# A change to a kernel

A Trainium2 kernel in raw Bass. Each change is traced through the code before it is run; then its result is given, and at the end why.

## The inputs

The reference program's inputs, by name, type and shape:

~~~text
x: float32 [6250, 512]
src: int32 [100000]
dst: int32 [100000]
node_vec1: float32 [6250, 1]
L0_gnn_W1: float32 [512, 8]
L0_gnn_b1: float32 [8]
L0_gnn_gamma: float32 [8]
L0_gnn_beta: float32 [8]
L0_gnn_W2: float32 [8, 512]
L0_gnn_b2: float32 [512]
L0_ffn_w_gate: float32 [1408, 512]
L0_ffn_w_up: float32 [1408, 512]
L0_ffn_w_down: float32 [512, 1408]
L1_gnn_alpha: float32 []
L1_gnn_W: float32 [512, 512]
L1_gnn_b: float32 [512]
L1_ffn_switch_w: float32 [16, 512]
L1_ffn_switch_b: float32 [16]
L1_ffn_expert_w: float32 [16, 512, 512]
L1_ffn_expert_b: float32 [16, 512]
~~~

## The kernel

This version passes the check below. Parts that the changes do not touch are left out, as marked.

~~~python
import concourse.bass as bass
from concourse import mybir
from contextlib import ExitStack
F32 = mybir.dt.float32
F32R = mybir.dt.float32r
BF16 = mybir.dt.bfloat16
F16 = mybir.dt.float16
I32 = mybir.dt.int32
I16 = mybir.dt.int16
U32 = mybir.dt.uint32
ALU = mybir.AluOpType
ACT = mybir.ActivationFunctionType
AX = mybir.AxisListType.X
ds = bass.ds
P = 128
N = 6250
D = 512
DK = D // P
NT = -(-N // P)
# ... lines 20 to 22 left out
EB = 7
EP = 112
C = EB * EP
U = 20
# ... lines 27 to 31 left out
CX = C + U - 1
BY_U = -(-(1 << 16) // U)
assert all(n * BY_U >> 16 == n // U for n in range(C + 2 * U))
Q = 7
CQ = C // Q
BY_Q = -(-(1 << 16) // Q)
# ... lines 38 to 48 stand in the diff
DX = max(CX, CN * Q)
RING = 4
BY_R = -(-(1 << 16) // RING)
assert all(n * BY_R >> 16 == n // RING for n in range(256))
# ... lines 53 to 55 left out
H = 8
H3 = 3 * H
HX = 32
F = 1408
FB = F // P
NX = 16
CAP = int(1.2 * N / NX)
ET = -(-CAP // P)
XW = D + 4
FIRST = 64
# ... lines 66 to 71 left out
        self.eng, self.sem, self.n, self.i, self.per = eng, sem, 0, None, 0
# ... lines 73 to 77 left out
    def step(self, ins):
        ins.then_inc(self.sem, 1)
        if self.i is None:
            self.n += 1
            self.eng.wait_ge(self.sem, self.n)
        else:
            self.k += 1
            self.eng.wait_ge(self.sem, self.i * self.per + (self.start + self.k))
def bc(ap, shape):
    return ap.to_broadcast(list(shape))
# ... lines 88 to 90 left out
def gather_units(nc, pool, table, srcT, msg, landed, msg_ready, first=0):
# ... lines 92 to 111 left out
def chunk_at(nc, first, b, k, size):
    at = nc.s_assert_within(first + b * U + k, 0, CX - size, skip_runtime_bounds_check_because=
                            "first + units * U <= CX, as block A computes the ranges")
    return ds(at, size)
def build_unit(nc, dve, c0, units, units_done, dstT, first, numbers, rel, onehot, msg, rest, mstage, split, related, ready, used, msg_ready):
    with dve.Fori(0, units) as b:
        n = built(nc, dve, units_done)
        dve.wait_ge(msg_ready, (c0 + (U + VS - 1)) // VS + b * (U // VS))
        dve.wait_ge(used, n + 1)
        at = chunk_at(nc, c0, b, 0, U)
        hi, mid, lo = (mstage[:, :, j * H:(j + 1) * H] for j in range(3))
        nc.vector.tensor_copy(hi, msg[:, at, :]).then_inc(split, 1)
        dve.wait_ge(split, n * 3 + 1)
        nc.vector.tensor_tensor(rest[:], msg[:, at, :], hi, ALU.subtract).then_inc(split, 1)
        dve.wait_ge(split, n * 3 + 2)
        nc.vector.tensor_copy(mid, rest[:]).then_inc(split, 1)
        dve.wait_ge(split, n * 3 + 3)
        nc.vector.tensor_tensor(lo, rest[:], mid, ALU.subtract)
        nc.vector.tensor_scalar(rel, dstT[:, at], first, None, ALU.subtract).then_inc(related, 1)
        dve.wait_ge(related, n + 1)
        full = (P, U // 2, P, 2)
        nc.vector.tensor_tensor(onehot, bc(numbers.unsqueeze(1), full), bc(rel.rearrange("p (g j) -> p g j", j=2).unsqueeze(2), full),
# ... lines 134 to 156 stand in the diff
        n = built(nc, pe, units_done)
# ... lines 158 to 164 stand in the diff
    _, units = tile_range(pe, ranges, t)
    for j in range(COLS):
        nc.tensor.matmul(acc[j * HX:(j + 1) * HX, :], own if j == 0 else zerob[:], identb[:], start=True, stop=False)
    with pe.Fori(0, units):
        n = built(nc, pe, units_done)
        pe.reg_mov(units_done, n + 1)
        pe.wait_ge(ready, n + 1)
# ... lines 172 to 174 left out
        last.then_inc(used, 1)
    for j in range(COLS):
        last = nc.tensor.matmul(acc[j * HX:(j + 1) * HX, :], zerob[:], identb[:], start=False, stop=True)
# ... lines 178 to 182 left out
        for step, j in steps:
# ... lines 184 to 248 left out
        self.gate, self.up, self.low, self.down = gate, up, low, down
        self.prepare = prepare
        self.build, self.sums, self.layer1 = build, sums, layer1
        self.stats, self.scale, self.norm, self.turn = stats, scale, norm, turn
        self.residual, self.stats_rows, self.scale_rows, self.rows = residual, stats_rows, scale_rows, rows
        self.enter, self.leave = enter, leave
def program(nc, x, src, dst, node_vec, W1, b1, gamma, beta, W2, b2, w_gate, w_up, w_down,
            alpha, Wg, bg, switch_w, switch_b, expert_w, expert_b, out):
    with ExitStack() as whole:
        def sb(ctx, name, shape, dt):
            return ctx.enter_context(nc.sbuf_tensor(name, shape, dt))
        def pb(ctx, name, shape, dt):
            return ctx.enter_context(nc.psum_tensor(name, shape, dt))
        stage_sems = []
        def sem(name):
            stage_sems.append(nc.alloc_semaphore(name=name))
            return stage_sems[-1]
# ... lines 266 to 269 left out
        def dram(name, shape, dt):
            return nc.dram_tensor(name, shape, dt, kind="Internal").ap()
# ... lines 272 to 277 stand in the diff
        hid2_rows = dram("hid2_rows", (NT * P, H), F32)
        x2_rows = dram("x2_rows", (NT * P, D), F32)
        xn2_rows = dram("xn2_rows", (NT * P, 2 * D), F16)
        wd_rows = dram("wd_rows", (FB, P, 2, D), F32)
        ident = sb(whole, "ident", [P, P], F32)
        identb = sb(whole, "identb", [P, P], BF16)
        iota = sb(whole, "iota", [P, P], F32)
        srcT = sb(whole, "srcT", [P, C], I32)
        dstT = sb(whole, "dstT", [P, DX], I16)
# ... lines 287 to 292 left out
        zerob = sb(whole, "zerob", [P, HX], BF16)
# ... lines 294 to 296 left out
        firsts = sb(convs, "firsts", [P, NT], F32)
        early_hi = sb(convs, "early_hi", [P, 4 * MC], F32)
        degroot = sb(convs, "degroot", [P, NT], F32)
# ... lines 300 to 306 stand in the diff
            dst_em = sb(ctx, "dst_em", [EP, EB * P], I32)
            src_f = sb(ctx, "src_f", [EP, EB * P], F32)
            dst_f = sb(ctx, "dst_f", [EP, EB * P], F32)
# ... lines 310 to 315 stand in the diff
            hi_b = sb(ctx, "hi_b", [P, C], BF16)
            mm = sb(ctx, "mm", [EP, 2, EB], F32)
            pres = sb(ctx, "pres", [EP, 3, EB, NT], F32)
            cid = sb(ctx, "cid", [EP, 2, EB], F32)
            span = sb(ctx, "span", [EP, 2, NT], F32)
            spanr = sb(ctx, "spanr", [2 * NT, 1], F32)
# ... lines 322 to 328 left out
            var = sb(ctx, "var", [P, 2, G], F32)
            nw = sb(ctx, "nw", [P, G], F32)
            degs = sb(ctx, "degs", [P, NT], F32)
# ... lines 332 to 354 left out
            def _(sp):
                full = (EP - 1) * EB * P
                EA = 96
                lists = ((dst, dst_em, "dst_in"), (src, src_em, "src_in"))
                for lst, em, done in lists:
                    sp.dma_start(em[0:EA, :], lst[0:EA * EB * P].rearrange("(p c) -> p c", p=EA)).then_inc(s[done], 16)
                sp.wait_ge(s["cleared"], 2)
                for lst, em, done in lists:
                    sp.dma_start(em[EA:EP - 1, :], lst[EA * EB * P:full].rearrange("(p c) -> p c", p=EP - 1 - EA)).then_inc(s[done], 16)
                    sp.dma_start(em[EP - 1:EP, 0:E - full], lst[full:E].rearrange("(p c) -> p c", p=1)).then_inc(s[done], 16)
# ... lines 365 to 375 left out
                sp.wait_ge(s["span"], 1)
                sp.dma_start(extremes.rearrange("m (p b) -> p m b", p=EP), mm[:]).then_inc(s["ext_out"], 16)
                sp.wait_ge(s["ranges"], 1)
# ... lines 379 to 385 stand in the diff
            @block.gpsimd
            def _(pool):
                own = Steps(pool, s["pool"])
                own.step(nc.gpsimd.memset(ident[:], 0.0))
                own.step(nc.gpsimd.affine_select(out=ident[:], in_=ident[:], compare_op=ALU.not_equal, fill=1.0,
                                                 base=0, pattern=[[-1, P]], channel_multiplier=1))
# ... lines 392 to 394 left out
                nc.gpsimd.iota(iota[:], [[1, P]], base=0, channel_multiplier=0,
                               allow_small_or_imprecise_dtypes=True)
                nc.gpsimd.iota(cid[:, 0, :], [[1, EB]], base=1, channel_multiplier=EB,
                               allow_small_or_imprecise_dtypes=True)
                nc.gpsimd.iota(cid[:, 1, :], [[-1, EB]], base=1000, channel_multiplier=-EB,
                               allow_small_or_imprecise_dtypes=True)
                nc.gpsimd.iota(firsts[:], [[P, NT]], base=0, channel_multiplier=0, allow_small_or_imprecise_dtypes=True)
                nc.gpsimd.memset(own3[:], 0.0)
                nc.gpsimd.memset(dstT[:, C:DX], FAR).then_inc(s["const"], 1)
                nc.gpsimd.iota(number[:], [[1, P], [0, 2]], base=0, channel_multiplier=0,
                               allow_small_or_imprecise_dtypes=True).then_inc(s["numbers"], 1)
            @block.vector
            def _(dve):
# ... lines 408 to 420 left out
                    dve.sem_inc(s["var"], 1)
# ... lines 422 to 455 left out
                    dve.sem_inc(s["span"], 1)
                def span_rows():
                    dve.wait_ge(s["span_ps"], 1)
                    nc.vector.tensor_reduce(spanr[:], pL[0][0:2 * NT, 0:EP], AX, ALU.max).then_inc(s["spanr"], 1)
                def tile_ranges():
                    dve.wait_ge(s["row_ps"], 1)
# ... lines 462 to 474 left out
                def source_rows():
                    dve.wait_ge(s["src_in"], 48)
                    own.step(nc.vector.tensor_single_scalar(hi_i[:], src_em[:], 7, ALU.arith_shift_right))
                    own.step(nc.vector.tensor_single_scalar(row_i[:], src_em[:], P - 1, ALU.bitwise_and))
                    nc.vector.scalar_tensor_tensor(src_f[:], row_i[:], float(NT), hi_i[:], ALU.mult, ALU.add).then_inc(s["lists_f"], 1)
                def low_ids():
# ... lines 481 to 486 stand in the diff
                dve.wait_ge(s["const"], 1)
                dve.wait_ge(s["cleared"], 2)
# ... lines 489 to 498 left out
                dve.wait_ge(s["numbers"], 1)
# ... lines 500 to 521 left out
                dve.sem_inc(s["degs"], 1)
# ... lines 523 to 527 left out
                dve.sem_inc(s["hid1"], 1)
# ... lines 529 to 563 left out
            def _(pe):
# ... lines 565 to 584 left out
                    nc.tensor.transpose(pL[1][0:1, 0:2 * NT], spanr[:], ident[0:2 * NT, 0:2 * NT]).then_inc(s["row_ps"], 1)
# ... lines 586 to 621 left out
                nc.tensor.matmul(pD[:, 0:NT], identb[:], zeros[:], start=False, stop=True).then_inc(s["hist"], 1)
# ... lines 623 to 625 left out
        wscale = sb(ffn, "wscale", [P, 2 * FB, DK // 2], F32)
        onehot = sb(ffn, "onehot", [P, U, P], BF16)
        mstage = sb(ffn, "mstage", [P, U, H3], BF16)
# ... lines 629 to 638 stand in the diff
            sc = sb(ctx, "sc", [P, 3, FB], F32)
            vec = sb(ctx, "vec", [P, 3, H], F32)
            agg = sb(ctx, "agg", [P, NT, H], F32)
            mean = sb(ctx, "mean", [P, NT], F32)
            var = sb(ctx, "bvar", [P, NT], F32)
# ... lines 644 to 646 left out
            sq = rest[:, 0].rearrange("p (t f) -> p t f", f=H)
            picked = sb(ctx, "picked", [P, 2, U, H], F32)
# ... lines 649 to 662 stand in the diff
            wdraw = sb(weights, "wdraw", [P, FB, P], F32)
            wdq = sb(weights, "wdq", [P, FB, P], F32)
            under_q = sb(weights, "under_q", [P, FB, P], F32)
            wdT = sb(weights, "wdT", [P, 2, FB, P], F32R)
            weights.close()
            onehots = [onehot, sb(ctx, "onehot_b", [P, U, P], BF16)]
            mstages = [mstage, sb(ctx, "mstage_b", [P, U, H3], BF16)]
            ext = sb(ctx, "ext", [1, 2, C], F32)
            ur = sb(ctx, "ur", [1, 3, CN], F32)
# ... lines 672 to 691 stand in the diff
                    w = (w_gate, w_up)[q % 2]
                    sp.dma_start(wraw[:, q % 2, :, :].rearrange("p a b -> p (a b)"), w[q // 2 * P:(q // 2 + 1) * P, :]).then_inc(w_in[q % 2], 16)
                def down(i):
                    if i > 0:
                        sp.wait_ge(s["d_wq"], i)
                    sp.dma_start(wdraw[:].rearrange("p a b -> p (a b)"), w_down[i * P:(i + 1) * P, :]).then_inc(wd_in, 16)
                def keep(i):
                    sp.wait_ge(s["d_lo"], (i + 1) * 3)
# ... lines 700 to 706 stand in the diff
                down(0)
# ... lines 708 to 722 stand in the diff
                sp.dma_start(ext[0:1, :, :], extremes.rearrange("(a m) c -> a m c", a=1)).then_inc(s["ext_in"], 16)
                sp.dma_start(tr[0:1, 0, :], lasts).then_inc(s["ext_in"], 16)
                sp.wait_ge(s["hid2"], 1)
                sp.dma_start(hid2_rows.rearrange("(p t) f -> p t f", t=NT), hid[:]).then_inc(s["stored"], 16)
                sp.wait_ge(s["stored"], 16)
            @block.gpsimd
# ... lines 729 to 734 stand in the diff
                gather_units(nc, pool, hid1_rows, srcT, msg, landed, s["msg"], 4 * M // V)
                pool.sem_inc(s["msg"], U // VS)
            @block.vector
            def _(dve):
                own = Steps(dve, s["dve"])
                def quantize(w, q, n):
                    full = (P, n, P)
                    scale, over, under = (sc[:, j, 0:n] for j in range(3))
# ... lines 743 to 749 left out
                def wide(q):
                    j, at = q % 2, q // 2 + q % 2 * FB
                    dve.wait_ge(w_in[j], (q // 2 + 1) * 16)
                    quantize(wraw[:, j], [wq[:, j], under_q[:, 0:DK]], DK)
                    even, odd = (sc[:, 0, 0:DK].rearrange("p (e b) -> p e b", b=2)[:, :, b] for b in range(2))
# ... lines 755 to 761 left out
                def wide_rest(q):
                    j, at = q % 2, q // 2 + q % 2 * FB
                    dve.wait_ge(s["hi"], q + 1)
                    nc.vector.tensor_tensor(wgu_lo[:, at], pW[:, j].rearrange("p (e b) c -> p e b c", b=2)[:, :, 1, :],
                                            wgu_hi[:, at].rearrange("p (e b) c -> p e b c", b=2)[:, :, 1, :].bitcast(F32),
                                            ALU.subtract).then_inc(s["lo_done"], 1)
                def down(i):
                    dve.wait_ge(wd_in, (i + 1) * 16)
                    quantize(wdraw[:], [wdq[:], under_q[:]], FB)
                    nc.vector.tensor_tensor(wdq[:], wdq[:], bc(sc[:, 0, 0:FB].unsqueeze(2), (P, FB, P)), ALU.mult).then_inc(s["d_wq"], 1)
                    dve.wait_ge(s["d_wq"], i + 1)
                def down_rest(i, m):
                    g = slice(4 * m, min(4 * m + 4, FB))
# ... lines 775 to 795 stand in the diff
                    if m == 0:
                        dve.wait_ge(s["reduced"], (q + 1) * MB)
                    if q > 0 or m > 0:
                        dve.wait_ge(s["picked"], q * 4 + m)
# ... lines 800 to 805 left out
                    if m == 3:
                        last = nc.vector.tensor_tensor(part[2], prest[:], part[1], ALU.subtract)
                    last.then_inc(s["picked"], 1)
# ... lines 809 to 834 stand in the diff
                        if kind == "down" and back == 0:
                            down(i)
                for m in range(4):
# ... lines 838 to 843 stand in the diff
                lists = ext[0:1].rearrange("a m (u q) -> a m u q", q=Q)
                own.step(nc.vector.tensor_reduce(u[0][:, 0:CQ], lists[:, 0], AX, ALU.min))
                own.step(nc.vector.tensor_reduce(u[1][:, 0:CQ], lists[:, 1], AX, ALU.max))
# ... lines 847 to 867 left out
                a, b = scan(nc, own, v, 2, 3, NT, ALU.max)
                own.step(nc.vector.tensor_add(v[4], v[a], tile))
# ... lines 870 to 876 stand in the diff
                    dve.wait_ge(s["agg"], t + 1)
# ... lines 878 to 885 stand in the diff
                        tile(h * 2 + (j + 1), 1 - j)
                        reduce(h * 2 + j, j)
# ... lines 888 to 890 left out
                full = (P, NT, H)
# ... lines 892 to 904 left out
                nc.vector.memset(sig[:], 0.0).then_inc(s["var"], 1)
# ... lines 906 to 919 left out
            def _(act):
                def wide(q):
                    act.wait_ge(s["ps"], q + 1)
                    nc.scalar.copy(wgu_hi[:, q // 2 + q % 2 * FB].rearrange("p a c -> p (a c)"),
                                   pW[:, q % 2].rearrange("p a c -> p (a c)")).then_inc(s["hi"], 1)
                def down(i, m):
                    if i > 0 and m == 0:
                        act.wait_ge(s["d_out"], i * 32)
                    g = slice(4 * m, min(4 * m + 4, FB))
# ... lines 929 to 975 stand in the diff
                    if q >= 2:
                        pe.wait_ge(s["lo_done"], q - 1)
# ... lines 978 to 980 left out
                def down(i, m):
                    if m == 0:
                        pe.wait_ge(s["d_wq"], i + 1)
                        pe.wait_ge(s["lo_done"], 2 * FB)
                    if i > 0 or m == 2:
                        pe.wait_ge(s["d_lo"], i * 3 + (1 if m == 2 else 0))
# ... lines 987 to 1014 stand in the diff
                        tile(h * 2 + j, j)
                tile(NT - 1, 0)
        next_stage()
        s = {n: sem("c_" + n) for n in (
# ... lines 1019 to 1021 left out
        landed = [sem(f"c_landed{h}") for h in range(2)]
        lo_in = [sem(f"c_lo_in{j}") for j in range(LR)]
        x_in = [sem(f"c_x_in{k}") for k in range(G)]
        x2_out = [sem(f"c_x2_out{k}") for k in range(G)]
        row_out = [sem(f"c_row_out{j}") for j in range(2)]
        wd_in = [sem(f"c_wd_in{j}") for j in range(2)]
        with ExitStack() as ctx:
            msg = sb(ctx, "msg_c", [P, CX, H], F32)
# ... lines 1030 to 1035 left out
            far = sb(ctx, "far_c", [P, 2, 4 * P], BF16)
            lo8 = sb(ctx, "lo8_c", [P, LR, 4 * P], BF16)
            los = sb(ctx, "los_c", [P, 2, 2, 4 * P], BF16)
            masked = sb(ctx, "masked_c", [P, 4, H, HT], F32)
# ... lines 1040 to 1092 left out
                pool.sem_inc(s["msg"], U // VS)
# ... lines 1094 to 1099 left out
                def low(g):
                    if g >= LR:
                        sp.wait_ge(s["ohs"], g - LR + 1)
                    sp.dma_start(lo8[:, g % LR, :], lo_rows[g * 4:g * 4 + 4, :].rearrange("c q -> (c q)").partition_broadcast(P)).then_inc(lo_in[g % LR], 16)
# ... lines 1104 to 1142 left out
                pe.sem_inc(s["down"], 2)
                def products(g):
                    pe.wait_ge(s["ohs"], g + 1)
                    if g >= 2:
                        pe.wait_ge(s["masked"], g - 1)
                    for k in range(4):
                        into = acc4[g % 2 * 2 + k // 2][:, k % 2 * H * HT:(k % 2 + 1) * H * HT]
                        for b in range(2):
                            for j in range(3):
                                last = nc.tensor.matmul(into, los[:, g % 2, b, k * P:(k + 1) * P], parts[:, j, b].rearrange("p f h -> p (f h)"),
                                                        start=(b == 0 and j == 0), stop=(b == 1 and j == 2))
                    last.then_inc(s["prod"], 1)
# ... lines 1155 to 1206 left out
                def down(i, g, f):
                    step = steps_before(i, g, f)
                    slot = (g * FB + f) % 2
                    if f == 0:
                        wait_alone(pe, s["x2"], i * G + GROUPS[g][0] + 1, s["fence_pe"])
                    wait_alone(pe, wd_in[slot], (i * FB + ((g * FB + f) // 2 + 1)) * 16, s["fence_pe"])
                    wait_alone(pe, s["h_lo"], step + 2, s["fence_pe"])
                    for j in range(len(GROUPS[g])):
                        h_hi, h_lo = (hT[:, slot, m, j * P:(j + 1) * P] for m in range(2))
                        for m, (h, w) in enumerate(((h_hi, 0), (h_hi, 1), (h_lo, 0))):
                            last = nc.tensor.matmul(acc4[j][:], h, wd[:, slot, w, :], start=(f == 0 and m == 0),
                                                    stop=(f == FB - 1 and m == 2))
                    last.then_inc(s["down"], 1)
# ... lines 1220 to 1222 left out
                def low(g):
                    act.wait_ge(lo_in[g % LR], (g // LR + 1) * 16)
                    if g > 0:
                        act.wait_ge(s["ohs"], g)
                    for k in range(2):
                        last = nc.scalar.activation(far[:, k, :], lo8[:, g % LR, :], ACT.Abs, bias=lanes[:, k:k + 1])
                    last.then_inc(s["far"], 1)
                    act.wait_ge(s["far"], g + 1)
                    if g >= 2:
                        act.wait_ge(s["prod"], g - 1)
                    for k in range(2):
                        last = nc.scalar.activation(los[:, g % 2, k, :], far[:, k, :], ACT.Relu, bias=lanes[:, 2:3], scale=-1.0)
                    last.then_inc(s["ohs"], 1)
# ... lines 1236 to 1308 left out
                def select(g):
                    dve.wait_ge(s["prod"], g + 1)
                    if g > 0:
                        dve.wait_ge(s["reduced"], g)
                    for k in range(4):
                        last = nc.vector.scalar_tensor_tensor(
                            masked[:, k], bc(iota[:, 0:HT].unsqueeze(1), (P, H, HT)), early_hi[:, 4 * g + k:4 * g + k + 1],
                            acc4[g % 2 * 2 + k // 2][:, k % 2 * H * HT:(k % 2 + 1) * H * HT].rearrange("p (f h) -> p f h", h=HT),
                            ALU.is_equal, ALU.mult)
                    last.then_inc(s["masked"], 1)
                    dve.wait_ge(s["masked"], g + 1)
                    nc.vector.tensor_reduce(msg[:, 4 * g:4 * g + 4, :].rearrange("p c f -> p (c f)"),
                                            masked[:].rearrange("p c f h -> p (c f) h"), AX, ALU.add).then_inc(s["reduced"], 1)
# ... lines 1322 to 1324 left out
                dve.sem_inc(s["parts"], 1)
# ... lines 1326 to 1328 left out
                dve.sem_inc(s["msg"], 4 * MC // VS)
# ... lines 1330 to 1333 left out
                def build(i, k, j):
                    T = i * G + k
                    before_tile(dve, "agg", i, k, 3)
                    nc.vector.tensor_copy(own_rows[:, j, :], own3[:, ds(T, 1), :].rearrange("p a b -> p (a b)")).then_inc(s["own_rows"], 1)
                    build_unit(nc, dve, *at_tile.pop(), units_done, dstT, first_id[:], numbers, rel, pairs, msg, mrest, mstage, s["split"], s["related"], s["onehot"], s["used"], s["msg"])
                    own.step(nc.vector.tensor_scalar_add(first_id[:], first_id[:], float(P)))
# ... lines 1340 to 1390 left out
                def low(i, g, f):
                    step, n, slot = steps_before(i, g, f), len(GROUPS[g]) * P, (g * FB + f) % 2
                    dve.wait_ge(s["hmul"], step + 2)
                    dve.wait_ge(s["h_hi"], step + 1)
                    nc.vector.tensor_tensor(hT[:, slot, 1, 0:n], sil[:, 0:n], hT[:, slot, 0, 0:n].bitcast(F32),
                                            ALU.subtract).then_inc(s["h_lo"], 1)
# ... lines 1397 to 1444 left out
            be = sb(ctx, "be", [P, 2, D], F32)
# ... lines 1446 to 1480 left out
            base = sb(ctx, "base", [P, G + 1, NX], F32)
# ... lines 1482 to 2042 left out
                    dve.sem_inc(s["var"], 1)
# ... lines 2044 to 2063 left out
                    dve.sem_inc(s["onehot"], 1)
# ... lines 2065 to 2178 left out
    parts = [out3[:, 0:NT, j * H:(j + 1) * H] for j in range(3)]
# ... lines 2180 to 2204 left out
~~~

## The check

Each version is built for the chip and then run in the instruction-level simulator with its race detector on. The run must end, and the outputs must be finite and agree with the reference within bounds. A version can fail by a data race, a semaphore race, a deadlock, NaN or inf, wrong values, a read of memory that it has not written, or a refusal by the build. The simulator fills memory that was never written with NaN and refuses most reads of bytes that still belong to an earlier tile.

## Change 1, to the kernel above

~~~diff
--- before.py
+++ after.py
@@ -38,11 +38,17 @@
 assert CQ * Q == C and all(n * BY_Q >> 16 == n // Q for n in range(C))
 BY_T = -(-(1 << 17) // NT)
 assert all(n * BY_T >> 17 == n // NT for n in range(NT * P)) and (NT * P - 1) * BY_T < 1 << 24
-M = 80
+M = 110
 MB = 5
+MW = 3
+MD = 10
+AHEAD = 3
 LR = 4
+LB = 6
+OUTSIDE = -2.0 ** 122
 HT = -(-NT // 2)
 assert 4 * M * P <= E and 4 * M % V == 0 and M % MB == 0 and 4 * MB == U
+assert (HT - 1) * -OUTSIDE < 2.0 ** 127
 MC = 8
 assert 4 * MC % V == 0 and MC <= M
 CN = CQ + NT + 1
@@ -134,23 +140,26 @@
                                 ALU.is_equal).then_inc(ready, 1)
         dve.reg_mov(units_done, n + 1)
         dve.wait_ge(ready, n + 1)
-def build(nc, dve, b, c0, t, firsts, dstT, ids, onehot, msg, mstage, ready, msg_ready):
+def build(nc, dve, b, n, c0, t, firsts, dstT, numbers, rel, pairs, msg, mstage, related, ready, msg_ready):
     dve.wait_ge(msg_ready, (c0 + (U + VS - 1)) // VS + b * (U // VS))
     at = chunk_at(nc, c0, b, 0, U)
+    nc.vector.tensor_scalar(rel, dstT[:, at], firsts[:, ds(t, 1)], None, ALU.subtract).then_inc(related, 1)
     nc.vector.tensor_copy(mstage[:], msg[:, at, :])
-    nc.vector.scalar_tensor_tensor(onehot[:], bc(ids.unsqueeze(1), (P, U, P)), firsts[:, ds(t, 1)],
-                                   bc(dstT[:, at].unsqueeze(2), (P, U, P)), ALU.add, ALU.is_equal).then_inc(ready, 1)
-def build_units_beside(nc, dve, t, units_done, free, ended, ranges, firsts, dstT, ids, onehot, msg, mstage, ready, used, msg_ready):
+    dve.wait_ge(related, n + 1)
+    full = (P, U // 2, P, 2)
+    nc.vector.tensor_tensor(pairs, bc(numbers.unsqueeze(1), full), bc(rel.rearrange("p (g j) -> p g j", j=2).unsqueeze(2), full),
+                            ALU.is_equal).then_inc(ready, 1)
+def build_units_beside(nc, dve, t, units_done, free, ended, ranges, firsts, dstT, numbers, rel, pairs, msg, mstage, related, ready, used, msg_ready):
     c0, units = tile_range(dve, ranges, t)
     with dve.Fori(0, units) as b:
         n = built(nc, dve, units_done)
         dve.wait_ge(used, nc.s_assert_within(dve.snap(free), 1, NT * (CU + 1) + 1, skip_runtime_bounds_check_because="units of the tiles, plus one"))
-        build(nc, dve, b, c0, t, firsts, dstT, ids, onehot, msg, mstage, ready, msg_ready)
+        build(nc, dve, b, n, c0, t, firsts, dstT, numbers, rel, pairs, msg, mstage, related, ready, msg_ready)
         dve.reg_mov(units_done, n + 1)
         dve.reg_mov(free, n + 2)
     dve.reg_mov(free, built(nc, dve, ended) + 1)
     dve.reg_mov(ended, built(nc, dve, units_done))
-def sum_rows(nc, pe, t, units_done, ranges, mstage, identb, zerob, acc, onehot, ready, used):
+def sum_rows(nc, pe, t, units_done, ranges, mstage, identb, zerob, acc, pairs, ready, used):
     _, units = tile_range(pe, ranges, t)
     nc.tensor.matmul(acc, identb[:], zerob[:, 0:H3], start=True, stop=False)
     with pe.Fori(0, units):
@@ -158,7 +167,7 @@
         pe.reg_mov(units_done, n + 1)
         pe.wait_ge(ready, n + 1)
         for k in range(U):
-            last = nc.tensor.matmul(acc, onehot[:, k, :], mstage[:, k, :], start=False, stop=False)
+            last = nc.tensor.matmul(acc, pairs[:, k // 2, :, k % 2], mstage[:, k, :], start=False, stop=False)
         last.then_inc(used, 1)
     return nc.tensor.matmul(acc, identb[:], zerob[:, 0:H3], start=False, stop=True)
 def sum_columns(nc, pe, t, units_done, ranges, own, mstage, identb, zerob, acc, onehot, ready, used):
@@ -272,6 +281,7 @@
         whole.enter_context(nc.allow_non_contiguous_dma(reason="small vectors and tables"))
         extremes = dram("extremes", (2, C), F32)
         lo_rows = dram("lo_rows", (C, P), BF16)
+        hi_rows = dram("hi_rows", (C, P), BF16)
         lasts = dram("lasts", (1, NT), F32)
         x3_rows = dram("x3_rows", (NT * P, XW), F32)
         hid1_rows = dram("hid1_rows", (NT * P, H3), BF16)
@@ -300,7 +310,7 @@
         s = {n: sem("a_" + n) for n in (
             "ext_out const cleared src_in dst_in w1_in stats xn xT_ps xT h_ps h_used "
             "dve lists_f lists_ps lists_used lo_hi ol oh hist_used hist "
-            "span var std degs degs_std span_ps spanr row_ps ranges lows numbers pool hid1 stored ".split())}
+            "span var std degs degs_std span_ps spanr row_ps ranges lows highs numbers pool hid1 stored ".split())}
         x_in = [[sem(f"a_x_in{j}_{k}") for k in range(G)] for j in range(2)]
         with ExitStack() as ctx:
             src_em = sb(ctx, "src_em", [EP, EB * P], I32)
@@ -310,6 +320,7 @@
             hi_i = sb(ctx, "hi_i", [EP, EB * P], I32)
             row_i = sb(ctx, "row_i", [EP, EB * P], I32)
             low_b = sb(ctx, "low_b", [EP, EB * P], BF16)
+            high_b = sb(ctx, "high_b", [EP, EB * P], BF16)
             hi_f = sb(ctx, "hi_f", [EP, EB, P], F32)
             lohi_i = sb(ctx, "lohi_i", [P, 3, C], I32)
             lo_b = sb(ctx, "lo_b", [P, C], BF16)
@@ -379,7 +390,9 @@
                 sp.dma_start(lasts, row[0:1, 0, :]).then_inc(s["ext_out"], 16)
                 sp.wait_ge(s["lows"], 1)
                 sp.dma_start(lo_rows.rearrange("(p c) q -> p (c q)", p=EP), low_b[:]).then_inc(s["ext_out"], 16)
-                sp.wait_ge(s["ext_out"], 48)
+                sp.wait_ge(s["highs"], 1)
+                sp.dma_start(hi_rows.rearrange("(p c) q -> p (c q)", p=EP), high_b[:]).then_inc(s["ext_out"], 16)
+                sp.wait_ge(s["ext_out"], 64)
                 sp.wait_ge(s["hid1"], 1)
                 sp.dma_start(hid1_rows.rearrange("(p t) f -> p t f", t=NT), packed[:]).then_inc(s["stored"], 16)
                 sp.wait_ge(s["stored"], 16)
@@ -481,6 +494,9 @@
                     own.step(nc.vector.tensor_single_scalar(hi_i[:], src_em[:], 2 * P - 1, ALU.bitwise_and))
                     own.step(nc.vector.tensor_copy(low_b[:], hi_i[:]))
                     dve.sem_inc(s["lows"], 1)
+                    own.step(nc.vector.tensor_single_scalar(hi_i[:], src_em[:], 8, ALU.arith_shift_right))
+                    own.step(nc.vector.tensor_copy(high_b[:], hi_i[:]))
+                    dve.sem_inc(s["highs"], 1)
                 first = {1: extreme_tiles, 2: lambda: turned_list(2), 3: lambda: turned_list(3), 4: spans, 6: span_rows, 7: tile_ranges}
                 nc.vector.memset(dst_em[96:EP, :], FAR).then_inc(s["cleared"], 1)
                 nc.vector.memset(src_em[96:EP, :], 0).then_inc(s["cleared"], 1)
@@ -629,10 +645,11 @@
         next_stage()
         s = {n: sem("b_" + n) for n in (
             "numbered lanes ext_in fence small_in wq ps hi lo_done dve msg onehot used agg agg_used var std hid2 stored "
-            "tail picked d_wq d_ps d_hi d_lo d_out ohs prod masked reduced parts far".split())}
+            "tail picked d_wq d_ps d_hi d_lo d_out evens odds blanked besides prod reduced parts far numbers related".split())}
         w_in = [sem(f"b_w_in{j}") for j in range(2)]
         wd_in = sem("b_wd_in")
-        lo_in = [sem(f"b_lo_in{j}") for j in range(LR)]
+        lo_in = [sem(f"b_lo_in{j}") for j in range(LB)]
+        hi_in = [sem(f"b_hi_in{j}") for j in range(LB)]
         landed = [sem(f"b_landed{h}") for h in range(2)]
         with ExitStack() as ctx:
             msg = sb(ctx, "msg_b", [P, CX, H3], BF16)
@@ -649,14 +666,18 @@
             prest = sb(ctx, "prest", [P, U, H], F32)
             sig = sb(ctx, "bsig", [P, 1], F32)
             number = sb(ctx, "number", [1, CN], F32)
-            lanes = sb(ctx, "lanes", [P, 3], F32)
-            far = sb(ctx, "far", [P, 2, 4 * P], BF16)
-            lo8 = sb(ctx, "lo8", [P, LR, 4 * P], BF16)
-            los = sb(ctx, "los", [P, 2, 2, 4 * P], BF16)
-            masked = sb(ctx, "masked", [P, 4, H, HT], F32)
+            lanes = sb(ctx, "lanes", [P, 4], F32)
+            far = sb(ctx, "far", [P, 4 * P], BF16)
+            lo8 = sb(ctx, "lo8", [P, LB, 4 * P], BF16)
+            hi8 = sb(ctx, "hi8", [HT, LB, 4 * P], BF16)
+            los = sb(ctx, "los", [P, AHEAD, 2, 4 * P], BF16)
+            beside = sb(ctx, "beside", [HT, AHEAD, 4 * P], BF16)
+            outside = sb(ctx, "outside", [HT, H, HT], BF16)
             parts = sb(ctx, "parts", [P, 3, 2, H, HT], BF16)
-            hiT = sb(ctx, "hiT", [P, 4 * M], F32)
-            hi8 = sb(ctx, "hi8", [P, 4 * M], I32)
+            hiT = sb(ctx, "hiT", [P, 4 * MC], F32)
+            hi_i = sb(ctx, "hi_i_b", [P, 4 * MC], I32)
+            numbers = sb(ctx, "numbers_b", [P, P, 2], BF16)[:]
+            rels = sb(ctx, "rels", [P, 2, U], BF16)
             weights = ExitStack()
             wraw = sb(weights, "wraw", [P, 2, DK, P], F32)
             wq = sb(weights, "wq", [P, 2, DK, P], F32)
@@ -672,20 +693,27 @@
             tr = sb(ctx, "tr", [1, 6, NT], F32)
             ti = sb(ctx, "ti", [1, 2, NT], I32)
             pW = pb(ctx, "pW", [P, 2, DK, P], F32)
-            pG = [pb(ctx, f"pG{j}", [P, 512], F32) for j in range(4)]
-            ids = pb(ctx, "ids_b", [P, 512], F32)[:, 0:P]
+            pG = [pb(ctx, f"pG{j}", [P, 2, 512], F32) for j in range(AHEAD)]
+            pairs = [o[:].rearrange("p u n -> p (u n)").rearrange("p (g n j) -> p g n j", n=P, j=2) for o in onehots]
             block = ctx.enter_context(nc.Block())
-            def piece_at(g):
-                if g < 4 * FB:
-                    return ("wide", g // 2) if g % 2 == 0 else None
-                i, r = divmod(g - (4 * FB + 1), 4)
-                return ("down", i) if r == 0 and 0 <= i < DK else None
+            def piece_at(g, back):
+                g -= back
+                if g < 0:
+                    return None, 0
+                if g < MW * 2 * FB:
+                    return ("wide", g // MW) if g % MW == 0 else (None, 0)
+                i, r = divmod(g - (MW * 2 * FB + 1), MD)
+                return ("down", i) if r == 0 and 0 <= i < DK else (None, 0)
+            assert MW * 2 * FB + 1 + MD * (DK - 1) + 3 < M
             @block.sync
             def _(sp):
                 def low(g):
-                    if g >= LR:
-                        sp.wait_ge(s["ohs"], g - LR + 1)
-                    sp.dma_start(lo8[:, g % LR, :], lo_rows[g * 4:g * 4 + 4, :].rearrange("c q -> (c q)").partition_broadcast(P)).then_inc(lo_in[g % LR], 16)
+                    if g >= LB:
+                        sp.wait_ge(s["evens"], g - LB + 1)
+                        sp.wait_ge(s["odds"], g - LB + 1)
+                        sp.wait_ge(s["besides"], g - LB + 1)
+                    sp.dma_start(lo8[:, g % LB, :], lo_rows[g * 4:g * 4 + 4, :].rearrange("c q -> (c q)").partition_broadcast(P)).then_inc(lo_in[g % LB], 16)
+                    sp.dma_start(hi8[:, g % LB, :], hi_rows[g * 4:g * 4 + 4, :].rearrange("c q -> (c q)").partition_broadcast(HT)).then_inc(hi_in[g % LB], 16)
                 def wide(q):
                     if q >= 2:
                         sp.wait_ge(s["wq"], q - 1)
@@ -700,7 +728,7 @@
                     for j in range(2):
                         sp.dma_start(wd_rows[:, :, j, i * P:(i + 1) * P].rearrange("b f o -> f b o"),
                                      wdT[:, j, :, :].bitcast(F32)).then_inc(s["d_out"], 16)
-                for g in range(LR):
+                for g in range(LB):
                     low(g)
                 wide(0)
                 wide(1)
@@ -708,15 +736,15 @@
                 for j, v in enumerate((b1, gamma, beta)):
                     sp.dma_start(vec[:, j, :], v.partition_broadcast(P)).then_inc(s["small_in"], 16)
                 for g in range(M):
-                    if g + LR < M:
-                        low(g + LR)
-                    for back in (0, 2):
-                        kind, i = piece_at(g - back) or (None, 0) if g >= back else (None, 0)
+                    if g + LB < M:
+                        low(g + LB)
+                    for back in (0, 3):
+                        kind, i = piece_at(g, back)
                         if back == 0 and kind == "wide" and i + 2 < 2 * FB:
                             wide(i + 2)
                         if back == 0 and kind == "down" and i + 1 < DK:
                             down(i + 1)
-                        if back == 2 and kind == "down":
+                        if back == 3 and kind == "down":
                             keep(i)
                 sp.wait_ge(s["d_out"], DK * 32)
                 sp.wait_ge(s["lo_done"], 2 * FB)
@@ -729,6 +757,12 @@
             def _(pool):
                 nc.gpsimd.memset(lanes[:, 2:3], 1.0).then_inc(s["lanes"], 1)
                 nc.gpsimd.iota(lanes[:, 0:2], [[-P, 2]], base=0, channel_multiplier=-1, allow_small_or_imprecise_dtypes=True).then_inc(s["lanes"], 1)
+                nc.gpsimd.iota(lanes[:, 3:4], [[0, 1]], base=P, channel_multiplier=1, allow_small_or_imprecise_dtypes=True).then_inc(s["lanes"], 1)
+                nc.gpsimd.memset(outside[:], 0.0).then_inc(s["blanked"], 1)
+                pool.wait_ge(s["blanked"], 1)
+                nc.gpsimd.affine_select(out=outside[:], in_=outside[:], compare_op=ALU.not_equal, fill=OUTSIDE, base=0,
+                                        pattern=[[0, H], [1, HT]], channel_multiplier=-1).then_inc(s["numbers"], 1)
+                nc.gpsimd.iota(numbers, [[1, P], [0, 2]], base=0, channel_multiplier=0, allow_small_or_imprecise_dtypes=True).then_inc(s["numbers"], 1)
                 nc.gpsimd.iota(number[:], [[1, CN]], base=0, channel_multiplier=0, allow_small_or_imprecise_dtypes=True).then_inc(s["numbered"], 1)
                 nc.gpsimd.memset(msg[:, C:CX, :], 0.0).then_inc(s["tail"], 1)
                 pool.wait_ge(s["tail"], 1)
@@ -775,21 +809,18 @@
                     dve.wait_ge(s["d_hi"], i * 3 + m + 1)
                     nc.vector.tensor_tensor(wdT[:, 1, g, :], pW[:, m % 2, 0:g.stop - g.start, :],
                                             wdT[:, 0, g, :].bitcast(F32), ALU.subtract).then_inc(s["d_lo"], 1)
-                def select(g):
+                def odd(g):
+                    dve.wait_ge(lo_in[g % LB], (g // LB + 1) * 16)
+                    if g >= AHEAD:
+                        dve.wait_ge(s["prod"], g - AHEAD + 1)
+                    nc.vector.tensor_scalar(los[:, g % AHEAD, 1, :], lo8[:, g % LB, :], lanes[:, 3:4], None, ALU.is_equal).then_inc(s["odds"], 1)
+                def pick(g):
                     dve.wait_ge(s["prod"], g + 1)
-                    if g > 0:
-                        dve.wait_ge(s["reduced"], g)
-                    for k in range(4):
-                        last = nc.vector.scalar_tensor_tensor(
-                            masked[:, k], bc(iota[:, 0:HT].unsqueeze(1), (P, H, HT)), hiT[:, 4 * g + k:4 * g + k + 1],
-                            pG[g % 2 * 2 + k // 2][:, k % 2 * H * HT:(k % 2 + 1) * H * HT].rearrange("p (f h) -> p f h", h=HT),
-                            ALU.is_equal, ALU.mult)
-                    last.then_inc(s["masked"], 1)
-                    dve.wait_ge(s["masked"], g + 1)
                     if g >= 2 * MB and g % MB == 0:
                         dve.wait_ge(s["picked"], (g // MB - 1) * 4 - 2)
-                    nc.vector.tensor_reduce(picked[:, g // MB % 2, 4 * (g % MB):4 * (g % MB) + 4, :].rearrange("p c f -> p (c f)"),
-                                            masked[:].rearrange("p c f h -> p (c f) h"), AX, ALU.add).then_inc(s["reduced"], 1)
+                    nc.vector.tensor_reduce(picked[:, g // MB % 2, 4 * (g % MB):4 * (g % MB) + 4, :].rearrange("p (b c) f -> p b (c f)", b=2),
+                                            pG[g % AHEAD][:, :, 0:2 * H * HT].rearrange("p b (c h) -> p b c h", h=HT),
+                                            AX, ALU.max).then_inc(s["reduced"], 1)
                 def split_picked(q, m):
                     value = picked[:, q % 2]
                     part = [msg[:, q * U:(q + 1) * U, j * H:(j + 1) * H] for j in range(3)]
@@ -809,26 +840,24 @@
                 for j in range(3):
                     own.step(nc.vector.tensor_copy(parts[:, j].rearrange("p k f h -> p h k f"),
                                                    own3[:, :, j * H:(j + 1) * H].rearrange("p (h k) f -> p h k f", k=2)))
-                own.step(nc.vector.tensor_scalar_mul(hi8[:], srcT[:, 0:4 * M], float(BY_T)))
-                own.step(nc.vector.tensor_single_scalar(hi8[:], hi8[:], 17, ALU.arith_shift_right))
-                own.step(nc.vector.scalar_tensor_tensor(hiT[:], hi8[:], -float(NT), srcT[:, 0:4 * M], ALU.mult, ALU.add))
-                own.step(nc.vector.tensor_copy(hi8[:], hiT[:]))
-                own.step(nc.vector.tensor_single_scalar(hi8[:], hi8[:], 1, ALU.arith_shift_right))
-                own.step(nc.vector.tensor_copy(hiT[:], hi8[:]))
-                nc.vector.tensor_copy(early_hi[:], hi8[:, 0:4 * MC])
                 dve.sem_inc(s["parts"], 1)
+                dve.wait_ge(s["lanes"], 3)
+                for g in range(AHEAD):
+                    odd(g)
                 for g in range(M):
-                    select(g)
+                    pick(g)
+                    if g + AHEAD < M:
+                        odd(g + AHEAD)
                     if g >= MB and g % MB < 4:
                         split_picked(g // MB - 1, g % MB)
-                    for back in (2, 1, 0):
-                        kind, i = piece_at(g - back) or (None, 0) if g >= back else (None, 0)
-                        if kind == "wide" and back == 1:
+                    for back in (3, 2, 0):
+                        kind, i = piece_at(g, back)
+                        if kind == "wide" and back == 2:
                             wide_rest(i)
-                        if kind == "down" and back == 1:
+                        if kind == "down" and back == 2:
                             down_rest(i, 0)
                             down_rest(i, 1)
-                        if kind == "down" and back == 2:
+                        if kind == "down" and back == 3:
                             down_rest(i, 2)
                         if kind == "wide" and back == 0:
                             wide(i)
@@ -838,6 +867,12 @@
                     split_picked(M // MB - 1, m)
                 dve.wait_ge(s["picked"], M // MB * 4)
                 dve.sem_inc(s["msg"], 4 * M // VS)
+                own.step(nc.vector.tensor_scalar_mul(hi_i[:], srcT[:, 0:4 * MC], float(BY_T)))
+                own.step(nc.vector.tensor_single_scalar(hi_i[:], hi_i[:], 17, ALU.arith_shift_right))
+                own.step(nc.vector.scalar_tensor_tensor(hiT[:], hi_i[:], -float(NT), srcT[:, 0:4 * MC], ALU.mult, ALU.add))
+                own.step(nc.vector.tensor_copy(hi_i[:], hiT[:]))
+                own.step(nc.vector.tensor_single_scalar(hi_i[:], hi_i[:], 1, ALU.arith_shift_right))
+                own.step(nc.vector.tensor_copy(early_hi[:], hi_i[:]))
                 dve.wait_ge(s["ext_in"], 32)
                 u = [ur[0:1, j, :] for j in range(3)]
                 own.step(nc.vector.memset(ur[:], 1.0))
@@ -870,7 +905,7 @@
                 own.step(nc.vector.tensor_scalar_add(v[5], v[4], 1.0))
                 own.step(nc.vector.tensor_sub(v[5][:, 1:NT], v[4][:, 1:NT], v[4][:, 0:NT - 1]))
                 own.step(nc.vector.tensor_copy(counts[:], v[5]))
-                own.step(nc.vector.tensor_copy(ids, iota[:]))
+                dve.wait_ge(s["numbers"], 2)
                 units_done, free, ended = (tally(dve, n) for n in ("units_done", "free", "ended"))
                 dve.reg_mov(free, 1)
                 def reduce(t, j):
@@ -878,8 +913,8 @@
                     nc.vector.tensor_reduce(agg[:, ds(t, 1), :].rearrange("p a b -> p (a b)"),
                                             pW[:, j, 0, 0:H3].rearrange("p (a f) -> p f a", f=H), AX, ALU.add).then_inc(s["agg_used"], 1)
                 def tile(t, j):
-                    build_units_beside(nc, dve, t, units_done, free, ended, ranges, firsts, dstT, ids, onehots[j], msg, mstages[j],
-                                       s["onehot"], s["used"], s["msg"])
+                    build_units_beside(nc, dve, t, units_done, free, ended, ranges, firsts, dstT, numbers, rels[:, j, :], pairs[j], msg, mstages[j],
+                                       s["related"], s["onehot"], s["used"], s["msg"])
                 tile(0, 0)
                 with dve.Fori(0, NT // 2) as h:
                     for j in range(2):
@@ -929,47 +964,48 @@
                     act.wait_ge(s["d_ps"], i * 3 + m + 1)
                     nc.scalar.copy(wdT[:, 0, g, :], pW[:, m % 2, 0:g.stop - g.start, :]).then_inc(s["d_hi"], 1)
                 def low(g):
-                    act.wait_ge(lo_in[g % LR], (g // LR + 1) * 16)
+                    act.wait_ge(lo_in[g % LB], (g // LB + 1) * 16)
                     if g > 0:
-                        act.wait_ge(s["ohs"], g)
-                    for k in range(2):
-                        last = nc.scalar.activation(far[:, k, :], lo8[:, g % LR, :], ACT.Abs, bias=lanes[:, k:k + 1])
-                    last.then_inc(s["far"], 1)
+                        act.wait_ge(s["evens"], g)
+                    nc.scalar.activation(far[:], lo8[:, g % LB, :], ACT.Abs, bias=lanes[:, 0:1]).then_inc(s["far"], 1)
+                    if g >= AHEAD:
+                        act.wait_ge(s["prod"], g - AHEAD + 1)
+                    act.wait_ge(hi_in[g % LB], (g // LB + 1) * 16)
+                    nc.scalar.activation(beside[:, g % AHEAD, :], hi8[:, g % LB, :], ACT.Abs, bias=lanes[0:HT, 0:1]).then_inc(s["besides"], 1)
                     act.wait_ge(s["far"], g + 1)
-                    if g >= 2:
-                        act.wait_ge(s["prod"], g - 1)
-                    for k in range(2):
-                        last = nc.scalar.activation(los[:, g % 2, k, :], far[:, k, :], ACT.Relu, bias=lanes[:, 2:3], scale=-1.0)
-                    last.then_inc(s["ohs"], 1)
-                act.wait_ge(s["lanes"], 2)
-                low(0)
-                low(1)
+                    nc.scalar.activation(los[:, g % AHEAD, 0, :], far[:], ACT.Relu, bias=lanes[:, 2:3], scale=-1.0).then_inc(s["evens"], 1)
+                act.wait_ge(s["lanes"], 3)
+                for g in range(AHEAD):
+                    low(g)
                 for g in range(M):
-                    if g + 2 < M:
-                        low(g + 2)
-                    for back in (1, 0):
-                        kind, i = piece_at(g - back) or (None, 0) if g >= back else (None, 0)
+                    for back in (2, 1):
+                        kind, i = piece_at(g, back)
+                        if kind == "down" and back == 2:
+                            down(i, 2)
                         if kind == "down" and back == 1:
-                            down(i, 2)
-                        if kind == "down" and back == 0:
                             down(i, 0)
                             down(i, 1)
-                        if kind == "wide" and back == 0:
+                        if kind == "wide" and back == 1:
                             wide(i)
+                    if g + AHEAD < M:
+                        low(g + AHEAD)
                 act.wait_ge(s["var"], 1)
                 nc.scalar.activation(rstd[:], var[:], ACT.Sqrt).then_inc(s["std"], 1)
             @block.tensor
             def _(pe):
                 def products(g):
-                    pe.wait_ge(s["ohs"], g + 1)
-                    if g >= 2:
-                        pe.wait_ge(s["masked"], g - 1)
+                    pe.wait_ge(s["besides"], g + 1)
+                    pe.wait_ge(s["evens"], g + 1)
+                    pe.wait_ge(s["odds"], g + 1)
+                    if g >= AHEAD:
+                        pe.wait_ge(s["reduced"], g - AHEAD + 1)
                     for k in range(4):
-                        into = pG[g % 2 * 2 + k // 2][:, k % 2 * H * HT:(k % 2 + 1) * H * HT]
+                        into = pG[g % AHEAD][:, k // 2, k % 2 * H * HT:(k % 2 + 1) * H * HT]
+                        nc.tensor.matmul(into, beside[:, g % AHEAD, k * P:(k + 1) * P], outside[:].rearrange("p f h -> p (f h)"), start=True, stop=False)
                         for b in range(2):
                             for j in range(3):
-                                last = nc.tensor.matmul(into, los[:, g % 2, b, k * P:(k + 1) * P], parts[:, j, b].rearrange("p f h -> p (f h)"),
-                                                        start=(b == 0 and j == 0), stop=(b == 1 and j == 2))
+                                last = nc.tensor.matmul(into, los[:, g % AHEAD, b, k * P:(k + 1) * P], parts[:, j, b].rearrange("p f h -> p (f h)"),
+                                                        start=False, stop=(b == 1 and j == 2))
                     last.then_inc(s["prod"], 1)
                 def wide(q):
                     pe.wait_ge(s["wq"], q + 1)
@@ -987,28 +1023,29 @@
                     for k in range(4 * m, min(4 * m + 4, FB)):
                         last = nc.tensor.transpose(pW[:, m % 2, k - 4 * m, :], wdq[:, k, :], ident[:])
                     last.then_inc(s["d_ps"], 1)
+                pe.wait_ge(s["numbers"], 1)
                 pe.wait_ge(s["parts"], 1)
-                products(0)
-                products(1)
+                for g in range(AHEAD):
+                    products(g)
                 for g in range(M):
-                    for back in (1, 0):
-                        kind, i = piece_at(g - back) or (None, 0) if g >= back else (None, 0)
+                    for back in (2, 1):
+                        kind, i = piece_at(g, back)
+                        if kind == "down" and back == 2:
+                            down(i, 2)
                         if kind == "down" and back == 1:
-                            down(i, 2)
-                        if kind == "down" and back == 0:
                             down(i, 0)
                             down(i, 1)
-                        if kind == "wide" and back == 0:
+                        if kind == "wide" and back == 1:
                             wide(i)
-                    if g + 2 < M:
-                        products(g + 2)
+                    if g + AHEAD < M:
+                        products(g + AHEAD)
                 pe.wait_ge(s["d_lo"], DK * 3)
                 pe.sem_inc(s["used"], 1)
                 pe.sem_inc(s["agg_used"], 2)
                 units_done = tally(pe, "units_done")
                 def tile(t, j):
                     pe.wait_ge(s["agg_used"], t + 1)
-                    sum_rows(nc, pe, t, units_done, ranges, mstages[j], identb, zerob, pW[:, j, 0, 0:H3], onehots[j],
+                    sum_rows(nc, pe, t, units_done, ranges, mstages[j], identb, zerob, pW[:, j, 0, 0:H3], pairs[j],
                              s["onehot"], s["used"]).then_inc(s["agg"], 1)
                 with pe.Fori(0, NT // 2) as h:
                     for j in range(2):
~~~

### Trace

1. The hunks in order.
 - Constants: M 80→110; new MW=3, MD=10, AHEAD=3, LB=6, OUTSIDE.
 - `build`, `build_units_beside`: `numbers`, `rel`, `pairs` and `related` replace `ids` and `onehot`; in `sum_rows`, `pairs` replaces `onehot`.
 - New DRAM `hi_rows`, SBUF `high_b`, semaphore `highs`; `ext_out` wait 48→64; `low_ids` grows by two steps.
 - Stage B semaphores `evens odds blanked besides numbers related`, `hi_in`; `ohs` and `masked` go.
 - Stage B SBUF: `far`, `lo8`, `los` resized; `hi8`, `beside`, `outside`, `numbers`, `rels` new. PSUM: `pG` becomes three two-bank tensors, `ids` goes.
 - Loops on SP, Pool, DVE, ACT and PE retimed; `early_hi` moves after the picks.

2. Constants. HT=25, and 24·2^122 < 2^127 holds. 110 % 5 = 0. The assert `4 * M % V == 0` needs V to divide 440; V, VS and the body of `gather_units` are left out, so 440 against them stays unproved. Pieces: wide at g=0,3,…,63, down at 67, 77, 87, 97; 66+1+30+3=100 < 110. At g=66, divmod(-1,10) gives r=9, so no piece.

3. Stage A. Is `hi_i` overwritten while `low_b` is still copied? `own.step` waits after each instruction, so no. `ext_out` receives extremes, lasts, lo and hi, 4·16=64, and SP waits for 64 before stage B reads `hi_rows`.

4. Is the selection arithmetic right? `parts` splits node tile t as (h k), so node = 256h+128k+p; the low byte is 128k+p and src>>8 = h, at most 24. `affine_select` keeps 0.0 where h-p≠0 and fills OUTSIDE on h=p, the form that makes `ident`. `beside[p,q]` = |hi_q - p|, since lane 0 is -p. The first matmul therefore leaves OUTSIDE·|hi_q-h|: zero at the right h, at most -2^122 elsewhere and always finite. The six part products add the value, and max returns it. Even one-hot is relu(1-|lo-p|); odd compares lo with lane 3 = 128+p. Both hold.

5. PSUM. `pW` is 4096 B, two banks; three `pG` of 4096 B are six; together eight of eight. One output uses 200 columns, with two groups per bank (0:200, 200:400). Does the second `start=True` damage the first group? The Trainium skill's PSUM page says that it clears bits over the bank, not data; k=0 has finished all seven matmuls before k=1 starts, so its sums stay. The K=25 matmul and the K=128 ones share row group 0, and the TensorE page has matmuls complete in program order. `pick` reads [P,2,16,25] and writes [P,2,16], chunk index b·2+c matching k.

6. Slots. `products(3)` reuses `pG[0]` after `reduced`≥1, that is after `pick(0)`. `odd(3)` and `low(3)` rewrite `los` and `beside` slot 0 after `prod`≥1. `far` has one slot: `low(g)` waits `evens`≥g, so the previous Relu has read it. SP's `low(6)` waits `evens`, `odds` and `besides`≥1, and the Relu comes after the Abs that read `lo8`, so all readers of slot 0 are covered. One transfer per slot is in flight on each `lo_in` or `hi_in`.

7. Can the engines wait in a circle? First trips: PE issues products 0..2 after ACT `low` 0..2 and DVE `odd` 0..2. DVE g=0: `pick(0)`, `odd(3)`, `wide(0)` (wq=1). PE g=1: `wide(0)` needs wq≥1, given at DVE g=0. ACT g=1: `wide(0)` needs ps≥1. DVE g=2: `wide_rest(0)` needs hi≥1, from ACT g=1. PE g=7: `wide(2)` needs lo_done≥1, from DVE g=2. In general PE at g needs DVE picks and odds of trip g, while DVE `pick(g)` needs PE trip g-3. No circle.
 Down i=1 at 77: DVE `down` at 77; PE and ACT m=0,1 at 78, ACT first waiting d_out≥32, which SP's keep(0) at 70 issues; DVE rests 0,1 at 79; PE m=2 at 79 waits d_lo≥4, from DVE 79, whose pick needs products issued at PE 76. DVE rest 2 at 80, SP keep at 80. SP at 80 waits DVE 80, which needs low ids up to 83, issued at SP trip 77. Last: g=109 has no piece and no further products; SP ends with d_out≥128.

8. Is `picked` overwritten early? At g=10, slot 0 is reused with the wait picked≥2, and the splits of q=0 were issued at g=5..8. The last split, q=21, fills msg chunks 420..439, and then `msg` rises by 440//VS.

9. Pool increments. PE waits `numbers`≥1, and both the `affine_select` and the following iota increment it. Could the iota count first? The GPSIMD page says completion requires all eight cores, and each core starts N+1 only after its share of N, so the first count belongs to `affine_select`. `blanked` separates the memset from the in-place select. DVE waits `numbers`≥2 and `lanes`≥3; ACT waits `lanes`≥3.

10. `build`. `rel` is bf16: ids 0..127 are exact, and a rounded larger or negative difference never falls into 0..127. RAW: `related`≥n+1, one increment per unit. WAR on `rels[:, j]`: within a tile, unit n+1 waits used≥n+2, so PE has consumed unit n, hence its compare finished. Across tiles, `free` demands that tile t-2, the last user of slot j, is consumed. The pair layout (10,128,2) fills 2560 elements, and PE reads `pairs[:, k // 2, :, k % 2]` at step 2 with the same indexing. The `ready` increment sits after the `mstage` copy on the in-order DVE.

11. `early_hi` is computed from `srcT` with stepped waits, in `hi_i` and `hiT` allocated outside the closed `weights` space; stage C reads it later. `ext` still waits for d_out and lo_done before reusing the weights' bytes.

12. SBUF growth in stage B: far -1024, lo8 +2048, hi8 +6144, los +2048, beside +3072, outside +400, masked -3200, hiT and old hi8 -2304, numbers 512, rels 80, lanes 4; about 7780 B. Stage A gains 1792 B. The totals cannot be formed because many allocations are left out.

13. Weighing. No printed line gives a race, a circle or a wrong number. Left open are a refusal over space or over V, and the unseen counting of `gather_units` when it starts at 440/V. The riskiest new access is the overwrite of a `pG` pair by `products(g)`, closed by `pe.wait_ge(s["reduced"], g - AHEAD + 1)`. The forecast is a pass.

Verdict before the run: it passes the check (chance of passing: 81 in 100).

### Result

The version passed the check. It also gave the right result on a Trainium2 chip.

## Why change 1 passed

A near version failed with a semaphore race:

~~~text
SemaphoreRace: Activation (I-6091) increments semaphore 128:b_outside from 1 to 2 and is not ordered after Pool (I-3146)'s wait for it >= 1, which can be met by Pool (I-3142) (incremented it to 1) and also by this update: on hardware the wait may pass after either.
~~~

From that version to this one:

~~~diff
--- before.py
+++ after.py
@@ -646,5 +646,5 @@
         s = {n: sem("b_" + n) for n in (
             "numbered lanes ext_in fence small_in wq ps hi lo_done dve msg onehot used agg agg_used var std hid2 stored "
-            "tail picked d_wq d_ps d_hi d_lo d_out evens odds outside prod reduced parts far numbers related".split())}
+            "tail picked d_wq d_ps d_hi d_lo d_out evens odds blanked besides prod reduced parts far numbers related".split())}
         w_in = [sem(f"b_w_in{j}") for j in range(2)]
         wd_in = sem("b_wd_in")
@@ -712,5 +712,5 @@
                         sp.wait_ge(s["evens"], g - LB + 1)
                         sp.wait_ge(s["odds"], g - LB + 1)
-                        sp.wait_ge(s["outside"], g - LB + 2)
+                        sp.wait_ge(s["besides"], g - LB + 1)
                     sp.dma_start(lo8[:, g % LB, :], lo_rows[g * 4:g * 4 + 4, :].rearrange("c q -> (c q)").partition_broadcast(P)).then_inc(lo_in[g % LB], 16)
                     sp.dma_start(hi8[:, g % LB, :], hi_rows[g * 4:g * 4 + 4, :].rearrange("c q -> (c q)").partition_broadcast(HT)).then_inc(hi_in[g % LB], 16)
@@ -759,6 +759,6 @@
                 nc.gpsimd.iota(lanes[:, 0:2], [[-P, 2]], base=0, channel_multiplier=-1, allow_small_or_imprecise_dtypes=True).then_inc(s["lanes"], 1)
                 nc.gpsimd.iota(lanes[:, 3:4], [[0, 1]], base=P, channel_multiplier=1, allow_small_or_imprecise_dtypes=True).then_inc(s["lanes"], 1)
-                nc.gpsimd.memset(outside[:], 0.0).then_inc(s["outside"], 1)
-                pool.wait_ge(s["outside"], 1)
+                nc.gpsimd.memset(outside[:], 0.0).then_inc(s["blanked"], 1)
+                pool.wait_ge(s["blanked"], 1)
                 nc.gpsimd.affine_select(out=outside[:], in_=outside[:], compare_op=ALU.not_equal, fill=OUTSIDE, base=0,
                                         pattern=[[0, H], [1, HT]], channel_multiplier=-1).then_inc(s["numbers"], 1)
@@ -972,5 +972,5 @@
                         act.wait_ge(s["prod"], g - AHEAD + 1)
                     act.wait_ge(hi_in[g % LB], (g // LB + 1) * 16)
-                    nc.scalar.activation(beside[:, g % AHEAD, :], hi8[:, g % LB, :], ACT.Abs, bias=lanes[0:HT, 0:1]).then_inc(s["outside"], 1)
+                    nc.scalar.activation(beside[:, g % AHEAD, :], hi8[:, g % LB, :], ACT.Abs, bias=lanes[0:HT, 0:1]).then_inc(s["besides"], 1)
                     act.wait_ge(s["far"], g + 1)
                     nc.scalar.activation(los[:, g % AHEAD, 0, :], far[:], ACT.Relu, bias=lanes[:, 2:3], scale=-1.0).then_inc(s["evens"], 1)
@@ -995,5 +995,5 @@
             def _(pe):
                 def products(g):
-                    pe.wait_ge(s["outside"], g + 2)
+                    pe.wait_ge(s["besides"], g + 1)
                     pe.wait_ge(s["evens"], g + 1)
                     pe.wait_ge(s["odds"], g + 1)
~~~

The place that broke in the near version was Pool's wait between two writes of one buffer. `nc.gpsimd.memset(outside[:], 0.0)` is followed by an `affine_select` that reads and rewrites `outside`, with a semaphore wait between them.

In the near version that wait was on `outside`, the semaphore ACT also raised once per `low(g)` from its `beside` write. ACT's first `beside` write is held only by `act.wait_ge(s["lanes"], 3)` and DMA waits; all three `lanes` counts come from instructions ahead of the memset. Nothing ordered ACT's increment after Pool's wait or after the memset's increment, so the wait for 1 could be met by ACT instead of the memset. The message names that pair: Activation (I-6091) raises `b_outside` from 1 to 2, unordered after Pool (I-3146)'s wait, which Pool (I-3142) or that update can meet. The rule comes from the message.

Here only the memset raises `blanked`, and only ACT's in-order writes raise `besides`. PE's threshold drops from `g + 2` to `g + 1` and SP's from `g - LB + 2` to `g - LB + 1`, as the memset's count is gone. PE also has `pe.wait_ge(s["numbers"], 1)` before reading `outside`. This version passed and was right on a chip; whether the near version harms a chip run was not run.

The trace in hindsight. The forecast was right. Step 9 came closest to the deciding place: "`blanked` separates the memset from the in-place select" is true, but it did not ask who else might raise that semaphore, and the last step named `pG` as riskiest instead. Steps 6 and 7, with their slot reuse and piece timing, recount correctly.

The 7780 B and 1792 B of growth, the eight PSUM banks and the piece trips all recount.

Steps 2 and 12 rested on left-out lines: `V` against 440, `gather_units`, and the unseen allocations. The pass settles those doubts.

To carry over. When a change adds a memset-then-modify setup on one engine and a per-trip count on another, list every increment of the semaphore each wait names; a setup wait needs a semaphore on which no unordered engine's increment can meet it instead, and the later thresholds must be recounted when the setup count is taken out.
